# A change to a kernel

A Trainium2 kernel in raw Bass. Each change is traced through the code before it is run; then its result is given, and at the end why.

## The inputs

The reference program's inputs, by name, type and shape:

~~~text
x: float32 [8, 64, 192, 192]
L0_conv_gn1_w: float32 [64]
L0_conv_gn1_b: float32 [64]
L0_conv_afno_w1: float32 [2, 4, 16, 16]
L0_conv_afno_b1: float32 [2, 4, 16]
L0_conv_afno_w2: float32 [2, 4, 16, 16]
L0_conv_afno_b2: float32 [2, 4, 16]
L0_conv_gn2_w: float32 [64]
L0_conv_gn2_b: float32 [64]
L0_conv_fe_w: float32 [64, 64]
L0_conv_fe_b: float32 [64]
L0_conv_g1_w: float32 [128, 64]
L0_conv_g1_b: float32 [128]
L0_conv_bn1_g: float32 [128]
L0_conv_bn1_b: float32 [128]
L0_conv_bn1_rm: float32 [128]
L0_conv_bn1_rv: float32 [128]
L0_conv_ca_w1: float32 [8, 128]
L0_conv_ca_b1: float32 [8]
L0_conv_ca_w2: float32 [128, 8]
L0_conv_ca_b2: float32 [128]
L0_conv_g2_w: float32 [64, 128]
L0_conv_g2_b: float32 [64]
L0_conv_bn2_g: float32 [64]
L0_conv_bn2_b: float32 [64]
L0_conv_bn2_rm: float32 [64]
L0_conv_bn2_rv: float32 [64]
L0_conv_g3_w: float32 [16, 64]
L0_conv_g3_b: float32 [16]
L0_conv_shared_w: float32 [2, 64, 64]
L0_conv_shared_b: float32 [2, 64]
L0_conv_expert_w: float32 [16, 64, 64]
L0_conv_expert_b: float32 [16, 64]
~~~

## The kernel

This version passes the check below. Parts that the changes do not touch are left out, as marked.

~~~python
from contextlib import ExitStack
import numpy as np
import concourse.bass as bass
from concourse import mybir
F32 = mybir.dt.float32
F32R = mybir.dt.float32r
I32 = mybir.dt.int32
ALU = mybir.AluOpType
ACT = mybir.ActivationFunctionType
AX = mybir.AxisListType
B, C, H, W = 8, 64, 192, 192
MODES = 32
NB = 4
BS = C // NB
E, TOPK = 16, 4
GROUPS = 8
GC = C // GROUPS
NPIX = H * W
EPS = 1e-5
P = 128
HH = H // 2
HW2 = HH * W
NM = MODES * MODES
KR = 2 * MODES
CG = 8
NG = C // CG
XT = 2 * CG * W
SLOTS = 4
UROW = 4
UPIX = UROW * W
UNITS = HH // UROW
BODY = 4
BODIES = UNITS // BODY
LROW = 2 * UROW
LPIX = LROW * W
BANK = 512
PAIR = 2 * BANK
STEP = 2 * PAIR
STEPS = HW2 // STEP
PAIRS = 2 * STEPS
OPEN = 16
TEMPERATURE = 2.0
LOG2E = float(np.log2(np.e))
CQ = CG // 2
GROUPS3 = PAIRS // 3
PARTS = UNITS + 2 * GROUPS3
LAG = BODY
CHAIN, GATE_CHAIN = 24, 17
def constants():
# ... lines 50 to 59 left out
    iy = np.tile(iy.reshape(KR, 2 * H), (2, 1))
    twice = np.where(k == 0, 1.0, 2.0)[:, None] / H
    ix = np.stack([cos.T * twice, -sin.T * twice], axis=1)
    ix = np.concatenate([ix[0::2], ix[1::2]]).reshape(KR, W)
    ix = np.tile(ix, (2, 1))
# ... lines 65 to 75 left out
    eye = np.eye(P)
    top = (c < C)[:, None]
    e = np.arange(E)
    before = np.tile((e[None, :] < e[:, None]).reshape(1, E * E), (P, 1))
    slot = np.tile(np.repeat(np.arange(TOPK), E)[None, :], (P, 1))
    index = np.tile(e[None, :], (P, 1))
# ... lines 82 to 85 left out
def block_diagonal(a):
    n, m = a.shape
    out = np.zeros((2 * n, 2 * m), a.dtype)
    out[:n, :m] = a
    out[n:, m:] = a
    return out
def laid_out(i):
    g = {k.removeprefix("L0_conv_"): np.asarray(v) for k, v in i.items()}
    def twice(v):
        return np.tile(v.reshape(-1, 1), (2, 1))
    def afno(w):
        full = np.zeros((2, C, 2, C), w.dtype)
        for n in range(NB):
            s = slice(n * BS, (n + 1) * BS)
            full[0, s, 0, s] = w[0, n]
            full[0, s, 1, s] = w[1, n]
            full[1, s, 0, s] = w[1, n]
            full[1, s, 1, s] = w[0, n]
        return full.reshape(P, P)
    experts = np.zeros((E, P, P + 1), g["expert_w"].dtype)
    for e in range(E):
        experts[e, :, :P] = block_diagonal(g["expert_w"][e].T)
        experts[e, :, P] = np.tile(g["expert_b"][e], 2)
# ... lines 109 to 114 left out
    return dict(
# ... lines 116 to 119 left out
        p_g1=np.tile(g["g1_w"].T, (2, 1)), p_ca1=g["ca_w1"].T, p_ca2=g["ca_w2"].T, p_g2=g["g2_w"].T,
        p_g3=g["g3_w"].T, p_g3b=np.tile(g["g3_b"].reshape(1, E), (P, 1)), p_experts=experts,
# ... lines 122 to 124 left out
def build(nc, d, out):
    ctx = ExitStack()
    with ctx:
        def sb(name, shape, dt=F32):
            return ctx.enter_context(nc.sbuf_tensor(name, shape, dt))
        def sem(name):
            return ctx.enter_context(nc.semaphore(name))
        g_dram = nc.dram_tensor("g_scratch", [B, 2, KR, C, HH], F32, kind="Internal").ap()
        big_h = sb("big_h", [P, HW2])
        big_f = sb("big_f", [P, HW2])
        g_all = sb("g_all", [P, C, HH])
        g_row = sb("g_row", [P, 2, UROW, C])
        y_buf = sb("y_buf", [P, 2, PAIR])
        con = {name: sb("c_" + name, [P, width]) for name, width in
               (("ix", W), ("top", 1), ("before", E * E), ("slot", TOPK * E), ("index", E))}
        par = {name: sb("w_" + name, [rows, width]) for name, rows, width in
               (("cols", P, 21), ("fe", P, P), ("g1", P, P), ("ca1", P, E // 2), ("ca2", E // 2, P), ("g2", P, C),
                ("g3", C, E), ("g3b", P, E))}
        scale2 = sb("scale2", [P, B])
        fe_b = sb("fe_b", [P, P])
        febias = sb("febias", [P, B])
        alpha = sb("alpha", [P, B])
        sh_hi, sh_lo = sb("sh_hi", [P, 2, P], F32R), sb("sh_lo", [P, 2, P], F32R)
        sel_hi, sel_lo = sb("sel_hi", [P, TOPK, P], F32R), sb("sel_lo", [P, TOPK, P], F32R)
        ones = sb("ones", [P, 1])
        mhalf = sb("mhalf", [P, 2])
        twos = sb("twos", [P, TOPK])
        bn = sb("bn", [P, 12])
        gf_parts = sb("gf_parts", [P, UNITS])
        gt = sb("gt", [P, 16])
        sc = sb("sc", [P, E])
        rank = sb("rank", [P, E])
        pick = sb("pick", [P, TOPK, E])
        picked = sb("picked", [P, TOPK, E])
        val = sb("val", [P, TOPK])
# ... lines 160 to 162 left out
        idxf = sb("idxf", [P, TOPK])
        idx = sb("idx", [P, TOPK], I32)
        def sharing(shapes):
            with ExitStack() as lent:
                return [lent.enter_context(nc.sbuf_tensor(name, shape, F32)) for name, shape in shapes]
        h2_wide, = sharing([("h2_wide", [C, P])])
        cmp_a, cmp_b = sharing([("cmp_a", [P, E, E]), ("cmp_b", [P, E, E])])
        w_sel = sb("w_sel", [P, TOPK, P + 1])
        first = {"by": (HH, 2 * KR), "bx": (HH, 4 * KR), "iy": (P, 2 * H), "grp_top": (P, P), "grp_all": (P, P),
                 "eye": (P, P)}
        first_par = {"sh0": (P, P), "sh1": (P, P), "w1": (P, P), "w2": (P, P)}
        views = sharing([("c_" + n, list(v)) for n, v in first.items()] + [("w_" + n, list(v)) for n, v in first_par.items()]
                        + [("sq_cg", [HH, 2, C]), ("sq_dup", [HH, 2, C]), ("st", [P, 32])])
        con.update(zip(first, views))
        par.update(zip(first_par, views[len(first):]))
        sq_cg, sq_dup, st = views[-3:]
        f_hi, f_lo = sb("f_hi", [P, 2, PAIR], F32R), sb("f_lo", [P, 2, PAIR], F32R)
        ps = ctx.enter_context(nc.psum_tensor("ps", [P, 8, BANK], F32))
        xt = [big_h[0:HH, s * XT:(s + 1) * XT].rearrange("p (h c x) -> p h c x", h=2, c=CG) for s in range(SLOTS)]
        sq = [big_h[0:HH, (SLOTS + n) * XT:(SLOTS + n + 1) * XT].rearrange("p (h c x) -> p h c x", h=2, c=CG) for n in range(2)]
        g_st = g_all[:, :, :].rearrange("p c y -> p (c y)").rearrange("p (n r y) -> p n r y", r=2, y=H)
        tt = big_f[0:HH, 0:2 * KR * C].rearrange("p (h k c) -> p h k c", h=2, k=KR)
        o = 2 * KR * C
        xk_modes = big_f[:, o:o + NM].rearrange("p (k c) -> p k c", c=C)
        x_modes, h_modes, o1, s_modes, tmp1, st_modes = (big_f[:, o + n * NM:o + (n + 1) * NM] for n in range(2, 8))
        t_sb = [big_f[:, o + (8 + n) * NM:o + (8 + n) * NM + CQ * W].rearrange("p (c x) -> p c x", x=W) for n in range(2)]
        wgt_s, wgt_x = y_buf[:, 0, :], y_buf[:, 1, :]
        st_v = st_modes.rearrange("p (k c) -> p k c", c=C)
        s_first, s_const = sem("first_const_loaded"), sem("const_loaded")
        s_setup, s_bnvar, s_bnrstd = sem("setup_chain"), sem("bn_var_ready"), sem("bn_rstd_ready")
        s_ready, s_half = sem("setup_done"), sem("powers_of_setup_ready")
        s_passed, s_gfree = sem("wait_passed"), sem("g_staging_free")
        s_xt = [sem(f"xt_loaded{s}") for s in range(SLOTS)]
        s_gst = [sem(f"g_stored{half}") for half in range(2)]
        s_f1, s_t, s_tr, s_tt = sem("f1_done"), sem("t_written"), sem("t_turned"), sem("turned_written")
        s_square = sem("squared")
        s_f2, s_xk, s_x = sem("f2_done"), sem("xk_written"), sem("x_done")
        s_stat, s_sums, s_var, s_rstd = sem("stats_ready"), sem("sums_done"), sem("variance_ready"), sem("rstd_ready")
        s_hm, s_w1, s_o1, s_w2, s_s = sem("h_modes_ready"), sem("w1_done"), sem("o1_written"), sem("w2_done"), sem("s_written")
        s_st, s_stw, s_g, s_gw = sem("st_done"), sem("st_written"), sem("g_done"), sem("g_written")
        s_nb2, s_fs, s_spec, s_chain = sem("shift2_ready"), sem("fe_shift_done"), sem("batch_modes_done"), sem("dve_chain")
        s_xl = [sem(f"x_loaded{s}") for s in range(2)]
        s_gall, s_grow, s_par = sem("g_loaded"), sem("g_rows_written"), sem("batch_weights_ready")
        s_srow, s_h, s_fe, s_feat = sem("s_rows_done"), sem("h_written"), sem("fe_done"), sem("feats_written")
        s_sh, s_shy, s_sacc = sem("shared_done"), sem("shared_gelu_done"), sem("shared_added")
        s_mm, s_ga, s_gd = sem("gate_matmul_done"), sem("gate_act_done"), sem("gate_dve_done")
        s_expo, s_pow = sem("exponents_ready"), sem("powers_written")
        s_gchain, s_idx, s_wsel = sem("gate_chain"), sem("indices_ready"), sem("experts_loaded")
        s_hi, s_lo = sem("feats_high_part_written"), sem("feats_low_part_written")
        s_whi, s_wlo = sem("experts_high_part_written"), sem("experts_low_part_written")
        s_ex, s_exy, s_eacc, s_store = sem("expert_done"), sem("expert_gelu_done"), sem("expert_added"), sem("out_stored")
        block = ctx.enter_context(nc.Block())
        x_y = d["x"].rearrange("b (g c) (h y) w -> (b g) h y c w", g=NG, h=2)
        x_c = d["x"].rearrange("b c (h y) w -> b h c (y w)", h=2)
        out_c = out.rearrange("b c (h y) w -> b h c (y w)", h=2)
        FIRST = ("by", "eye")
        CONSTS = (len(con) - len(FIRST) + len(par) + 2) * 16
        col = lambda n: par["cols"][:, n:n + 1]
        def alone(eng):
            eng.sem_inc(s_passed, 1)
        @block.sync
        def _(sp):
# ... lines 225 to 236 left out
            def load_x(b, l, s):
                for h in range(2):
                    sp.dma_start(big_h[h * C:(h + 1) * C, bass.ds(l * LPIX, LPIX)],
                                 x_c[bass.ds(b, 1), h, :, bass.ds(l * LPIX, LPIX)].rearrange("b c n -> (b c) n"))\
                      .then_inc(s_xl[s], 16)
            def load_g(b, part):
                c = slice(part * C // 2, (part + 1) * C // 2)
                for h in range(2):
                    sp.dma_start(g_all[h * KR:(h + 1) * KR, c], g_dram[bass.ds(b, 1), h, :, c].rearrange("b m c y -> (b m) c y"))\
                      .then_inc(s_gall, 16)
            def store(b, n):
                sp.wait_ge(s_eacc, OPEN + (b * PAIRS + (n + 1) * 2) * TOPK)
                alone(sp)
                sp.wait_ge(s_store, 16 * OPEN + (b * STEPS + n) * 32)
                alone(sp)
                for h in range(2):
                    sp.dma_start(out_c[bass.ds(b, 1), h, :, bass.ds(n * STEP, STEP)].rearrange("b c n -> (b c) n"),
                                 big_h[h * C:(h + 1) * C, bass.ds(n * STEP, STEP)]).then_inc(s_store, 16)
            def batch(b, last):
                with sp.Fori(1, BODIES) as r:
                    for l in range(2):
                        sp.wait_ge(s_h, OPEN + b * UNITS + (r - 1) * BODY + 2 * l + 2)
                        alone(sp)
                        load_x(b, r * 2 + l, l)
                sp.wait_ge(s_idx, b + 1)
                alone(sp)
                for k in range(TOPK):
                    e = sp.value_load(idx[0:1, k:k + 1], min_val=0, max_val=E - 1)
                    sp.dma_start(w_sel[:, k], d["p_experts"][bass.ds(e, 1)].rearrange("e p n -> (e p) n")).then_inc(s_wsel, 16)
                for n in range(2):
                    store(b, n)
                if not last:
                    sp.wait_ge(s_grow, (b + 1) * UNITS)
                    alone(sp)
                    for part in range(2):
                        load_g(b + 1, part)
                    sp.wait_ge(s_store, 16 * OPEN + (b * STEPS + 2) * 32)
                    alone(sp)
                    for l in range(2):
                        load_x(b + 1, l, l)
# ... lines 277 to 291 left out
        def _(pe):
# ... lines 293 to 300 left out
            def f1(b, q):
                s = q % SLOTS
                pe.wait_ge(s_xt[s], (b * 2 + q // SLOTS + 1) * 32)
                pe.wait_ge(s_t, OPEN + b * NG + q)
                alone(pe)
                for c2 in range(CQ // 2):
                    for h in range(2):
                        for cq in range(2):
                            c = cq * CQ + 2 * c2
                            i = mm(ps[cq * KR:(cq + 1) * KR, c2, 0:2 * W], con["by"][:, h * KR:(h + 1) * KR],
                                   xt[s][:, h, c:c + 2, :].rearrange("p c x -> p (c x)"), start=(h == 0), stop=(h == 1))
                i.then_inc(s_f1, 1)
            def turn(b, q):
                pe.wait_ge(s_t, OPEN + b * NG + q + 1)
                pe.wait_ge(s_tt, OPEN + b * NG + q)
                for xc in range(2):
                    for c in range(CQ):
                        i = nc.tensor.transpose(ps[0:HH, 2 + xc, c * P:(c + 1) * P], t_sb[q % 2][:, c, xc * HH:(xc + 1) * HH],
                                                con["eye"][:, :])
                i.then_inc(s_tr, 1)
            def modes(b, tiles):
                def tile(q):
                    if tiles and q < NG:
                        f1(b + 1, q)
                    if tiles and q >= 1:
                        turn(b + 1, q - 1)
# ... lines 327 to 351 left out
                pe.wait_ge(s_stat, 3 * b + 2)
                mm(ps[:, 6, 2:4], con["grp_top"][:, :], st[:, 0:2], start=True, stop=True).then_inc(s_sums, 1)
                tile(2)
                pe.wait_ge(s_hm, b + 1)
# ... lines 356 to 378 left out
                for g in range(8):
                    if g == 1:
                        tile(6)
                        pe.wait_ge(s_stat, 3 * b + 3)
                        mm(ps[:, 6, 0:2], con["grp_all"][:, :], st[:, 16:18], start=True, stop=True).then_inc(s_sums, 1)
                        tile(7)
                        pe.wait_ge(s_nb2, b + 1)
                        mm(ps[:, 6, 4:5], par["fe"][:, :], st[:, 20:21], start=True, stop=True).then_inc(s_fs, 1)
                        tile(8)
                        pe.wait_ge(s_spec, OPEN + b + 1)
# ... lines 389 to 408 left out
            def srows(b, u, j):
                pe.wait_ge(s_grow, b * UNITS + u + 1)
                pe.wait_ge(s_h, OPEN + b * UNITS + u)
                alone(pe)
                for r in range(UROW):
                    for h in range(2):
                        k = slice(h * C, (h + 1) * C)
                        i = mm(ps[k, r // 2, (r % 2) * W:(r % 2 + 1) * W], g_row[k, j % 2, r, :], con["ix"][k, :],
                               start=True, stop=True)
                i.then_inc(s_srow, 1)
            def fe(b, u):
                pe.wait_ge(s_h, OPEN + b * UNITS + u + 1)
                pe.wait_ge(s_feat, OPEN + b * UNITS + u)
                for half in range(2):
                    i = mm(ps[:, 2 + half, 0:2 * W], fe_b[:, :], big_h[:, bass.ds(u * UPIX + half * 2 * W, 2 * W)],
                           start=True, stop=True)
                i.then_inc(s_fe, 1)
            def conv(bank, w_hi, w_lo, slot, n):
                for w, f, part in ((w_lo, f_hi, 0), (w_hi, f_lo, 1), (w_hi, f_hi, 2)):
                    for half in range(2):
                        i = mm(ps[:, bank + half, 0:n], w, f[:, slot, half * n:(half + 1) * n], start=(part == 0), stop=(part == 2))
                return i
            def shared(b, u, j, convs=(0, 1)):
                pe.wait_ge(s_lo, b * PARTS + u + 1)
                alone(pe)
                for k in convs:
                    pe.wait_ge(s_shy, OPEN + (b * UNITS + u - 1) * 2 + k + 1)
                    conv(4 + 2 * k, sh_hi[:, k, :], sh_lo[:, k, :], j % 2, 2 * W).then_inc(s_sh, 1)
            def expert(b, g, j):
                if j < 2:
                    pe.wait_ge(s_lo, b * PARTS + UNITS + 2 * g + j + 1)
                    alone(pe)
                for k in range(TOPK):
                    pe.wait_ge(s_exy, OPEN + (b * PAIRS + 3 * g + j - 1) * TOPK + k + 1)
                    if j < 2:
                        i = conv(2 * k, sel_hi[:, k, :], sel_lo[:, k, :], j, BANK)
                    else:
                        for half in range(2):
                            i = mm(ps[:, 2 * k + half, :], w_sel[:, k, 0:P],
                                   big_f[:, bass.ds((3 * g + j) * PAIR + half * BANK, BANK)], start=True, stop=True)
                    i.then_inc(s_ex, 1)
            pe.wait_ge(s_gw, OPEN + B * 8)
            with pe.Fori(0, B) as b:
                pe.wait_ge(s_par, b + 1)
                pe.wait_ge(s_exy, OPEN + b * PAIRS * TOPK)
                for u in range(LAG):
                    srows(b, u, u)
                    if u:
                        fe(b, u - 1)
                with pe.Fori(LAG // BODY, BODIES) as r:
                    for j in range(BODY):
                        srows(b, r * BODY + j, j)
                        fe(b, r * BODY + j - 1)
                        shared(b, r * BODY + j - LAG, j)
                fe(b, UNITS - 1)
                u = UNITS - LAG
                shared(b, u, u, (0,))
                pe.wait_ge(s_gd, 2 * b + 1)
                mm(ps[:, 0, 0:1], par["g1"][:, :], gt[:, 0:1], start=True, stop=True).then_inc(s_mm, 1)
                shared(b, u, u, (1,))
                pe.wait_ge(s_ga, 4 * b + 1)
                mm(ps[0:E // 2, 0, 1:2], par["ca1"][:, :], gt[:, 1:2], start=True, stop=True).then_inc(s_mm, 1)
                shared(b, u + 1, u + 1, (0,))
                pe.wait_ge(s_ga, 4 * b + 2)
                mm(ps[:, 0, 2:3], par["ca2"][:, :], gt[0:E // 2, 2:3], start=True, stop=True).then_inc(s_mm, 1)
                shared(b, u + 1, u + 1, (1,))
                pe.wait_ge(s_gd, 2 * b + 2)
                mm(ps[0:C, 0, 3:4], par["g2"][:, :], gt[:, 4:5], start=True, stop=True).then_inc(s_mm, 1)
                shared(b, u + 2, u + 2, (0,))
                pe.wait_ge(s_ga, 4 * b + 4)
                mm(ps[:, 0, 8:8 + E], h2_wide[:, :], par["g3"][:, :], start=True, stop=True).then_inc(s_mm, 1)
                shared(b, u + 2, u + 2, (1,))
                shared(b, u + 3, u + 3)
                pe.wait_ge(s_wlo, b + 1)
                pe.wait_ge(s_shy, OPEN + (b + 1) * UNITS * 2)
                alone(pe)
                with pe.Fori(0, GROUPS3) as g:
                    for j in range(3):
                        expert(b, g, j)
        @block.scalar
        def _(act):
            a = nc.scalar.activation
            act.sem_inc(s_t, OPEN)
            act.sem_inc(s_tt, OPEN)
            act.sem_inc(s_gw, OPEN)
            act.sem_inc(s_feat, OPEN)
            act.sem_inc(s_shy, OPEN)
            act.sem_inc(s_exy, OPEN)
            def t_out(b, q):
                act.wait_ge(s_f1, OPEN + b * NG + q + 1)
                act.wait_ge(s_tr, OPEN + b * NG + q - 1)
                a(t_sb[q % 2].rearrange("p (a c) x -> p a (c x)", a=2), ps[:, 0:2, 0:2 * W], ACT.Copy).then_inc(s_t, 1)
            def turned_out(b, q):
                act.wait_ge(s_tr, OPEN + b * NG + q + 1)
                act.wait_ge(s_f2, OPEN + b)
                for xc in range(2):
                    src = ps[0:HH, 2 + xc, :].rearrange("p (c u k) -> p k u c", c=CQ, u=2)
                    dst = tt[:, xc, :, q * CG:(q + 1) * CG].rearrange("p k (u c) -> p k u c", u=2)
                    i = a(dst, src, ACT.Copy)
                i.then_inc(s_tt, 1)
            def modes(b, tiles):
                def tile(q):
                    if tiles and q < NG:
                        t_out(b + 1, q)
                    if tiles and q >= 1:
                        turned_out(b + 1, q - 1)
# ... lines 515 to 523 left out
                act.wait_ge(s_st, b + 1)
                a(st_modes.rearrange("p (a n) -> p a n", a=2), ps[:, 4:6, :], ACT.Copy).then_inc(s_stw, 1)
                tile(5)
                act.wait_ge(s_gfree, OPEN + b)
# ... lines 528 to 546 left out
            def feats(b, u):
                act.wait_ge(s_fe, b * UNITS + u + 1)
                a(big_f[:, bass.ds(u * UPIX, UPIX)].rearrange("p (a n) -> p a n", a=2), ps[:, 2:4, 0:2 * W], ACT.Gelu,
                  bias=gt[:, 10:11], accum_out=gf_parts[:, bass.ds(u, 1)]).then_inc(s_feat, 1)
            def unit_high(b, u, j):
                act.wait_ge(s_feat, OPEN + b * UNITS + u + 1)
                act.wait_ge(s_sh, OPEN + (b * UNITS + u - 1) * 2)
                alone(act)
                a(f_hi[:, j % 2, 0:UPIX], big_f[:, bass.ds(u * UPIX, UPIX)], ACT.Copy).then_inc(s_hi, 1)
            def pair_high(b, g, j):
                act.wait_ge(s_ex, OPEN + (b * PAIRS + 3 * g - 2 + j) * TOPK)
                a(f_hi[:, j, :], big_f[:, bass.ds((3 * g + j) * PAIR, PAIR)], ACT.Copy).then_inc(s_hi, 1)
            def shared_gelu(b, u, convs=(0, 1)):
                for k in convs:
                    act.wait_ge(s_sh, OPEN + (b * UNITS + u) * 2 + k + 1)
                    act.wait_ge(s_sacc, OPEN + (b * UNITS + u - 1) * 2 + k + 1)
                    a(y_buf[:, k, 0:UPIX].rearrange("p (a n) -> p a n", a=2), ps[:, 4 + 2 * k:6 + 2 * k, 0:2 * W], ACT.Gelu,
                      bias=col(SB0 + k)).then_inc(s_shy, 1)
            def expert_gelu(b, p):
                for k in range(TOPK):
                    act.wait_ge(s_ex, OPEN + (b * PAIRS + p) * TOPK + k + 1)
                    act.wait_ge(s_eacc, OPEN + (b * PAIRS + p) * TOPK + k - 1)
                    a(y_buf[:, k % 2, :].rearrange("p (a n) -> p a n", a=2), ps[:, 2 * k:2 * k + 2, :], ACT.Gelu,
                      bias=w_sel[:, k, P:P + 1]).then_inc(s_exy, 1)
            act.wait_ge(s_spec, OPEN + B)
            with act.Fori(0, B) as b:
                act.wait_ge(s_par, b + 1)
                act.wait_ge(s_eacc, OPEN + b * PAIRS * TOPK)
                for u in range(LAG - 1):
                    feats(b, u)
                unit_high(b, 0, 0)
                with act.Fori(LAG // BODY, BODIES) as r:
                    for j in range(BODY):
                        feats(b, r * BODY + j - 1)
                        unit_high(b, r * BODY + j - LAG + 1, j + 1)
                        shared_gelu(b, r * BODY + j - LAG)
                feats(b, UNITS - 1)
                u = UNITS - LAG
                unit_high(b, u + 1, u + 1)
                shared_gelu(b, u, (0,))
                act.wait_ge(s_mm, 5 * b + 1)
                a(gt[:, 1:2], ps[:, 0, 0:1], ACT.Gelu, bias=bn[:, 1:2], scale=bn[:, 2:3]).then_inc(s_ga, 1)
                shared_gelu(b, u, (1,))
                act.wait_ge(s_mm, 5 * b + 2)
                a(gt[0:E // 2, 2:3], ps[0:E // 2, 0, 1:2], ACT.Gelu, bias=par["cols"][0:E // 2, CAB1:CAB1 + 1])\
                    .then_inc(s_ga, 1)
                unit_high(b, u + 2, u + 2)
                shared_gelu(b, u + 1)
                act.wait_ge(s_mm, 5 * b + 4)
                a(gt[0:C, 5:6], ps[0:C, 0, 3:4], ACT.Gelu, bias=bn[0:C, 5:6], scale=bn[0:C, 4:5]).then_inc(s_ga, 1)
                act.wait_ge(s_ga, 4 * b + 3)
                a(h2_wide[:, :], con["before"][0:C, 0:P], ACT.Identity, bias=gt[0:C, 5:6], scale=0.0).then_inc(s_ga, 1)
                unit_high(b, u + 3, u + 3)
                shared_gelu(b, u + 2)
                pair_high(b, 0, 0)
                act.wait_ge(s_wsel, (b + 1) * TOPK * 16)
                a(sel_hi[:, :, :], w_sel[:, :, 0:P], ACT.Copy).then_inc(s_whi, 1)
                shared_gelu(b, u + 3)
                pair_high(b, 0, 1)
                act.wait_ge(s_sacc, OPEN + (b + 1) * UNITS * 2)
                alone(act)
                def group(g, last):
                    for j in range(3):
                        expert_gelu(b, 3 * g + j)
                        if j < 2 and not last:
                            pair_high(b, g + 1, j)
                with act.Fori(0, GROUPS3 - 1) as g:
# ... lines 614 to 616 left out
        def _(pool):
# ... lines 618 to 624 left out
            nc.gpsimd.memset(twos[:, :], 2.0)
            nc.gpsimd.memset(mhalf[:, :], -0.5).then_inc(s_half, 1)
            pool.sem_inc(s_gfree, OPEN)
            pool.wait_ge(s_half, 1)
            pool.wait_ge(s_bnvar, 1)
            nc.gpsimd.tensor_tensor(bn[:, 8:10], bn[:, 6:8], mhalf[:, :], ALU.pow).then_inc(s_bnrstd, 1)
            with pool.Fori(0, B) as b:
                pool.wait_ge(s_var, 2 * b + 1)
                nc.gpsimd.tensor_tensor(st[:, 6:7], st[:, 5:6], mhalf[:, 0:1], ALU.pow).then_inc(s_rstd, 1)
                pool.wait_ge(s_var, 2 * b + 2)
                nc.gpsimd.tensor_tensor(st[:, 25:26], st[:, 24:25], mhalf[:, 0:1], ALU.pow).then_inc(s_rstd, 1)
                for half in range(2):
                    n = slice(half * 8, half * 8 + 8)
# ... lines 638 to 647 left out
            def rows(b, u, j):
                pool.wait_ge(s_srow, OPEN + b * UNITS + u - 1)
                nc.gpsimd.tensor_copy(g_row[:, j % 2], g_all[:, :, bass.ds(u * UROW, UROW)].rearrange("p c y -> p y c"))\
                    .then_inc(s_grow, 1)
            with pool.Fori(0, B) as b:
# ... lines 653 to 657 left out
                pool.wait_ge(s_expo, 2 * b + 1)
                nc.gpsimd.tensor_tensor(gt[:, 13:14], twos[:, 0:1], gt[:, 3:4], ALU.pow).then_inc(s_pow, 1)
                pool.wait_ge(s_expo, 2 * b + 2)
                nc.gpsimd.tensor_tensor(ex[:, :], twos[:, :], expo[:, :], ALU.pow).then_inc(s_pow, 1)
        @block.vector
        def _(dve):
            v = nc.vector
            stt, ts, tt_ = v.scalar_tensor_tensor, v.tensor_scalar, v.tensor_tensor
            MUL, ADD, SUB = ALU.mult, ALU.add, ALU.subtract
            def chained(semaphore, base):
                count = [0]
                def link(ins):
                    count[0] += 1
                    ins.then_inc(semaphore, 1)
                    dve.wait_ge(semaphore, base + count[0])
                return link, count
# ... lines 674 to 678 left out
            def s_(n):
                return st[:, n:n + 1]
            MEAN, MEANSQ = float(H) / (GC * NPIX), 1.0 / (GC * NPIX)
            def squares(b, q):
                s = q % SLOTS
                dve.wait_ge(s_xt[s], (b * 2 + q // SLOTS + 1) * 32)
                dve.wait_ge(s_square, OPEN + b * NG + q - 1)
                for h in range(2):
                    for c in range(CG):
                        i = v.tensor_tensor_reduce(out=sq[q % 2][:, h, c, :], in0=xt[s][:, h, c, :], in1=xt[s][:, h, c, :], scale=1.0,
                                                   scalar=0.0, op0=MUL, op1=ADD, accum_out=sq_cg[:, h, q * CG + c:q * CG + c + 1])
                i.then_inc(s_square, 1)
            def modes(b, tiles):
                link, n_chain = chained(s_chain, b * CHAIN)
                def tile(q):
                    if tiles:
                        squares(b + 1, q)
                dve.wait_ge(s_square, OPEN + (b + 1) * NG)
                tt_(sq_dup[:, 0, :], sq_cg[:, 0, :], sq_cg[:, 1, :], ADD)
                tt_(sq_dup[:, 1, :], sq_cg[:, 0, :], sq_cg[:, 1, :], ADD).then_inc(s_stat, 1)
                dve.wait_ge(s_stat, 3 * b + 1)
                tile(0)
# ... lines 701 to 711 left out
                link(stt(s_(4), s_(2), s_(2), s_(3), MUL, SUB))
                ts(s_(5), s_(4), -1.0, EPS, MUL, ADD).then_inc(s_var, 1)
                dve.wait_ge(s_rstd, 2 * b + 1)
                link(tt_(s_(7), s_(6), col(GN1W), MUL))
# ... lines 716 to 718 left out
                link(ts(h_modes, x_modes, s_(7), None, MUL))
                stt(h_modes[0:C, 0:1], st[0:C, 9:10], -float(H), h_modes[0:C, 0:1], MUL, ADD).then_inc(s_hm, 1)
                tile(3)
                dve.wait_ge(s_w2, b + 1)
                link(ts(s_modes.rearrange("p (a n) -> p a n", a=2), ps[:, 6:8, :], col(AB2), None, ADD))
                stt(s_modes[0:C, 0:1], st[0:C, 9:10], -float(H), s_modes[0:C, 0:1], MUL, ADD).then_inc(s_s, 1)
                dve.wait_ge(s_s, b + 1)
                tile(4)
# ... lines 727 to 736 left out
                link(stt(s_(14), x_modes[:, 0:1], s_(8), s_modes[:, 0:1], MUL, ADD))
                tt_(s_(17), s_(14), top, MUL).then_inc(s_stat, 1)
                tile(5)
                dve.wait_ge(s_sums, 3 * b + 3)
                link(ts(s_(21), ps[:, 6, 1:2], MEAN, None, MUL))
                link(ts(s_(22), ps[:, 6, 0:1], MEANSQ, None, MUL))
                link(stt(s_(23), s_(21), s_(21), s_(22), MUL, SUB))
                ts(s_(24), s_(23), -1.0, EPS, MUL, ADD).then_inc(s_var, 1)
                dve.wait_ge(s_rstd, 2 * b + 2)
                link(tt_(s_(26), s_(25), col(GN2W), MUL))
                stt(s_(20), s_(21), s_(26), col(GN2B), MUL, SUB).then_inc(s_nb2, 1)
                link(v.tensor_copy(scale2[:, bass.ds(b, 1)], s_(26)))
                dve.wait_ge(s_fs, b + 1)
                stt(febias[:, bass.ds(b, 1)], ps[:, 6, 4:5], -1.0, col(FEB), MUL, ADD).then_inc(s_spec, 1)
                dve.wait_ge(s_spec, OPEN + b + 1)
                assert n_chain[0] == CHAIN, n_chain
                tile(6)
                tile(7)
            for q in range(NG):
                squares(0, q)
            dve.wait_ge(s_const, CONSTS)
            link, _n = chained(s_setup, 0)
            link(v.memset(ones[:, :], 1.0))
            for k in range(2):
                link(v.tensor_copy(sh_hi[:, k, :], par[f"sh{k}"][:, :]))
                link(tt_(sh_lo[:, k, :], par[f"sh{k}"][:, :], sh_hi[:, k, :], SUB))
            for w in ("w1", "w2"):
                q = par[w][C:P, 0:C]
                link(ts(q, q, -1.0, None, MUL))
            link(ts(bn[:, 6:7], col(BN1RV), EPS, None, ADD))
            link(ts(bn[:, 7:8], col(BN2RV), EPS, None, ADD))
            v.tensor_copy(bn[:, 10:11], bn[:, 6:7]).then_inc(s_bnvar, 1)
            dve.wait_ge(s_bnrstd, 1)
            link(tt_(bn[:, 0:1], bn[:, 8:9], col(BN1G), MUL))
            link(tt_(bn[:, 1:2], col(G1B), col(BN1RM), SUB))
            link(stt(bn[:, 1:2], bn[:, 1:2], bn[:, 0:1], col(BN1B), MUL, ADD))
            link(ts(bn[:, 2:3], bn[:, 0:1], 1.0 / NPIX, None, MUL))
            link(tt_(bn[:, 4:5], bn[:, 9:10], col(BN2G), MUL))
            link(tt_(bn[:, 5:6], col(G2B), col(BN2RM), SUB))
            link(stt(bn[:, 5:6], bn[:, 5:6], bn[:, 4:5], col(BN2B), MUL, ADD))
            ts(bn[:, 3:4], col(CAB2), -2.0 * LOG2E, None, MUL).then_inc(s_ready, 1)
            with dve.Fori(0, B - 1) as b:
                modes(b, True)
            modes(B - 1, False)
            def h_unit(b, u, l, s):
                dve.wait_ge(s_xl[s], (b * BODIES + l + 1) * 32)
                dve.wait_ge(s_srow, OPEN + b * UNITS + u + 1)
                hv = big_h[:, bass.ds(u * UPIX, UPIX)].rearrange("p (a n) -> p a n", a=2)
                stt(hv, hv, gt[:, 11:12], ps[:, 0:2, 0:2 * W], MUL, ADD).then_inc(s_h, 1)
            def unit_low(b, u, j):
                dve.wait_ge(s_hi, b * PARTS + u + 1)
                dve.wait_ge(s_sh, OPEN + (b * UNITS + u - 1) * 2)
                tt_(f_lo[:, j % 2, 0:UPIX], big_f[:, bass.ds(u * UPIX, UPIX)], f_hi[:, j % 2, 0:UPIX], SUB).then_inc(s_lo, 1)
            def pair_low(b, g, j):
                dve.wait_ge(s_hi, b * PARTS + UNITS + 2 * g + j + 1)
                dve.wait_ge(s_ex, OPEN + (b * PAIRS + 3 * g - 2 + j) * TOPK)
                tt_(f_lo[:, j, :], big_f[:, bass.ds((3 * g + j) * PAIR, PAIR)], f_hi[:, j, :], SUB).then_inc(s_lo, 1)
            def shared_add(b, u, convs=(0, 1)):
                hv = big_h[:, bass.ds(u * UPIX, UPIX)]
                for k in convs:
                    dve.wait_ge(s_shy, OPEN + (b * UNITS + u) * 2 + k + 1)
                    dve.wait_ge(s_sacc, OPEN + (b * UNITS + u) * 2 + k)
                    stt(hv, y_buf[:, k, 0:UPIX], 0.5, hv, MUL, ADD).then_inc(s_sacc, 1)
            def expert_add(b, p):
                hv = big_h[:, bass.ds(p * PAIR, PAIR)]
                for k in range(TOPK):
                    dve.wait_ge(s_exy, OPEN + (b * PAIRS + p) * TOPK + k + 1)
                    dve.wait_ge(s_eacc, OPEN + (b * PAIRS + p) * TOPK + k)
                    stt(hv, y_buf[:, k % 2, :], gate[:, k:k + 1], hv, MUL, ADD).then_inc(s_eacc, 1)
            with dve.Fori(0, B) as b:
                link, n_chain = chained(s_gchain, b * GATE_CHAIN)
                v.tensor_copy(gt[:, 10:11], febias[:, bass.ds(b, 1)])
                v.tensor_copy(gt[:, 11:12], alpha[:, bass.ds(b, 1)])
                link(v.tensor_copy(gt[:, 12:13], scale2[:, bass.ds(b, 1)]))
                ts(fe_b[:, :], par["fe"][:, :], gt[:, 12:13], None, MUL).then_inc(s_par, 1)
                for u in range(LAG):
                    h_unit(b, u, u // BODY, u % BODY // 2)
                unit_low(b, 0, 0)
                with dve.Fori(LAG // BODY, BODIES) as r:
                    for j in range(BODY):
                        h_unit(b, r * BODY + j, r, j // 2)
                        unit_low(b, r * BODY + j - LAG + 1, j + 1)
                        shared_add(b, r * BODY + j - LAG)
                u = UNITS - LAG
                dve.wait_ge(s_feat, OPEN + (b + 1) * UNITS)
                v.tensor_reduce(gt[:, 0:1], gf_parts[:, :], AX.X, ADD).then_inc(s_gd, 1)
                unit_low(b, u + 1, u + 1)
                shared_add(b, u, (0,))
                shared_add(b, u, (1,))
                unit_low(b, u + 2, u + 2)
                dve.wait_ge(s_mm, 5 * b + 3)
                ts(gt[:, 3:4], ps[:, 0, 2:3], -2.0 * LOG2E, bn[:, 3:4], MUL, ADD).then_inc(s_expo, 1)
                dve.wait_ge(s_pow, 2 * b + 1)
                link(ts(gt[:, 14:15], gt[:, 13:14], 1.0, None, ADD))
                link(v.reciprocal(gt[:, 15:16], gt[:, 14:15]))
                tt_(gt[:, 4:5], gt[:, 1:2], gt[:, 15:16], MUL).then_inc(s_gd, 1)
                shared_add(b, u + 1)
                dve.wait_ge(s_mm, 5 * b + 5)
                link(tt_(sc[:, :], ps[:, 0, 8:8 + E], par["g3b"][:, :], ADD))
                s_j = sc[:, :].rearrange("p (a j) -> p a j", a=1).to_broadcast([P, E, E])
                s_e = sc[:, :].rearrange("p (e a) -> p e a", a=1).to_broadcast([P, E, E])
                link(tt_(cmp_a[:, :, :], s_j, s_e, ALU.is_gt))
                link(tt_(cmp_b[:, :, :], s_j, s_e, ALU.is_equal))
                link(tt_(cmp_b[:, :, :], cmp_b[:, :, :], con["before"][:, :].rearrange("p (e j) -> p e j", e=E), MUL))
                link(tt_(cmp_a[:, :, :], cmp_a[:, :, :], cmp_b[:, :, :], ADD))
                link(v.tensor_reduce(rank[:, :], cmp_a[:, :, :], AX.X, ADD))
                over_k = lambda t: t.rearrange("p (a e) -> p a e", a=1).to_broadcast([P, TOPK, E])
                link(tt_(pick[:, :, :], con["slot"][:, :].rearrange("p (k e) -> p k e", k=TOPK), over_k(rank[:, :]),
                         ALU.is_equal))
                link(tt_(picked[:, :, :], pick[:, :, :], over_k(con["index"][:, :]), MUL))
                link(v.tensor_reduce(idxf[:, :], picked[:, :, :], AX.X, ADD))
                ts(idx[:, :], idxf[:, :], float(E - 1), None, ALU.min).then_inc(s_idx, 1)
                link(tt_(picked[:, :, :], pick[:, :, :], over_k(sc[:, :]), MUL))
                link(v.tensor_reduce(val[:, :], picked[:, :, :], AX.X, ADD))
                ts(expo[:, :], val[:, :], val[:, 0:1], LOG2E / TEMPERATURE, SUB, MUL).then_inc(s_expo, 1)
                unit_low(b, u + 3, u + 3)
                shared_add(b, u + 2)
                pair_low(b, 0, 0)
                dve.wait_ge(s_whi, b + 1)
                tt_(sel_lo[:, :, :], w_sel[:, :, 0:P], sel_hi[:, :, :], SUB).then_inc(s_wlo, 1)
                shared_add(b, u + 3)
                dve.wait_ge(s_pow, 2 * b + 2)
                link(v.tensor_reduce(gt[:, 7:8], ex[:, :], AX.X, ADD))
                link(v.reciprocal(gt[:, 8:9], gt[:, 7:8]))
                link(ts(gate[:, :], ex[:, :], gt[:, 8:9], None, MUL))
                assert n_chain[0] == GATE_CHAIN, n_chain
                pair_low(b, 0, 1)
                alone(dve)
                def group(g, last):
                    for j in range(3):
                        expert_add(b, 3 * g + j)
                        if j < 2 and not last:
                            pair_low(b, g + 1, j)
                with dve.Fori(0, GROUPS3 - 1) as g:
                    group(g, False)
                group(GROUPS3 - 1, True)
def kernel(**inputs):
    import concourse.bacc as bacc
    from concourse.bass_utils import run_bass_kernel_spmd
    nc = bacc.Bacc("TRN2", target_bir_lowering=False, num_devices=1)
    arrays = {k: np.ascontiguousarray(a) for k, a in {**laid_out(inputs), **constants()}.items()}
    d = {k: nc.dram_tensor(k, a.shape, mybir.dt.from_np(a.dtype), kind="ExternalInput").ap() for k, a in arrays.items()}
    out = nc.dram_tensor("out", (B, C, H, W), F32, kind="ExternalOutput").ap()
    build(nc, d, out)
    r = run_bass_kernel_spmd(nc, [arrays], core_ids=[0])
    return r.results[0]["out"]
~~~

## The check

Each version is built for the chip and then run in the instruction-level simulator with its race detector on. The run must end, and the outputs must be finite and agree with the reference within bounds. A version can fail by a data race, a semaphore race, a deadlock, NaN or inf, wrong values, a read of memory that it has not written, or a refusal by the build. The simulator fills memory that was never written with NaN and refuses most reads of bytes that still belong to an earlier tile.

## Change 1, to the kernel above

~~~diff
--- before.py
+++ after.py
@@ -136,18 +136,16 @@
         g_row = sb("g_row", [P, 2, UROW, C])
         y_buf = sb("y_buf", [P, 2, PAIR])
         con = {name: sb("c_" + name, [P, width]) for name, width in
-               (("ix", W), ("top", 1), ("before", E * E), ("slot", TOPK * E), ("index", E))}
+               (("ix", W), ("before", E * E), ("slot", TOPK * E), ("index", E))}
         par = {name: sb("w_" + name, [rows, width]) for name, rows, width in
                (("cols", P, 21), ("fe", P, P), ("g1", P, P), ("ca1", P, E // 2), ("ca2", E // 2, P), ("g2", P, C),
                 ("g3", C, E), ("g3b", P, E))}
-        scale2 = sb("scale2", [P, B])
+        scale2 = sb("scale2", [P, B + 1])
         fe_b = sb("fe_b", [P, P])
-        febias = sb("febias", [P, B])
-        alpha = sb("alpha", [P, B])
+        febias = sb("febias", [P, B + 1])
+        alpha = sb("alpha", [P, B + 1])
         sh_hi, sh_lo = sb("sh_hi", [P, 2, P], F32R), sb("sh_lo", [P, 2, P], F32R)
         sel_hi, sel_lo = sb("sel_hi", [P, TOPK, P], F32R), sb("sel_lo", [P, TOPK, P], F32R)
-        ones = sb("ones", [P, 1])
-        mhalf = sb("mhalf", [P, 2])
         twos = sb("twos", [P, TOPK])
         bn = sb("bn", [P, 12])
         gf_parts = sb("gf_parts", [P, UNITS])
@@ -169,13 +167,13 @@
         cmp_a, cmp_b = sharing([("cmp_a", [P, E, E]), ("cmp_b", [P, E, E])])
         w_sel = sb("w_sel", [P, TOPK, P + 1])
         first = {"by": (HH, 2 * KR), "bx": (HH, 4 * KR), "iy": (P, 2 * H), "grp_top": (P, P), "grp_all": (P, P),
-                 "eye": (P, P)}
+                 "eye": (P, P), "top": (P, 1)}
         first_par = {"sh0": (P, P), "sh1": (P, P), "w1": (P, P), "w2": (P, P)}
         views = sharing([("c_" + n, list(v)) for n, v in first.items()] + [("w_" + n, list(v)) for n, v in first_par.items()]
-                        + [("sq_cg", [HH, 2, C]), ("sq_dup", [HH, 2, C]), ("st", [P, 32])])
+                        + [("sq_cg", [HH, 2, C]), ("sq_dup", [HH, 2, C]), ("st", [P, 32]), ("ones", [P, 1]), ("mhalf", [P, 2])])
         con.update(zip(first, views))
         par.update(zip(first_par, views[len(first):]))
-        sq_cg, sq_dup, st = views[-3:]
+        sq_cg, sq_dup, st, ones, mhalf = views[-5:]
         f_hi, f_lo = sb("f_hi", [P, 2, PAIR], F32R), sb("f_lo", [P, 2, PAIR], F32R)
         ps = ctx.enter_context(nc.psum_tensor("ps", [P, 8, BANK], F32))
         xt = [big_h[0:HH, s * XT:(s + 1) * XT].rearrange("p (h c x) -> p h c x", h=2, c=CG) for s in range(SLOTS)]
@@ -207,7 +205,7 @@
         s_sh, s_shy, s_sacc = sem("shared_done"), sem("shared_gelu_done"), sem("shared_added")
         s_mm, s_ga, s_gd = sem("gate_matmul_done"), sem("gate_act_done"), sem("gate_dve_done")
         s_expo, s_pow = sem("exponents_ready"), sem("powers_written")
-        s_gchain, s_idx, s_wsel = sem("gate_chain"), sem("indices_ready"), sem("experts_loaded")
+        s_gchain, s_idx, s_wsel = sem("gate_chain"), sem("indices_ready"), [sem(f"expert{k}_loaded") for k in range(TOPK)]
         s_hi, s_lo = sem("feats_high_part_written"), sem("feats_low_part_written")
         s_whi, s_wlo = sem("experts_high_part_written"), sem("experts_low_part_written")
         s_ex, s_exy, s_eacc, s_store = sem("expert_done"), sem("expert_gelu_done"), sem("expert_added"), sem("out_stored")
@@ -262,7 +260,7 @@
                 alone(sp)
                 for k in range(TOPK):
                     e = sp.value_load(idx[0:1, k:k + 1], min_val=0, max_val=E - 1)
-                    sp.dma_start(w_sel[:, k], d["p_experts"][bass.ds(e, 1)].rearrange("e p n -> (e p) n")).then_inc(s_wsel, 16)
+                    sp.dma_start(w_sel[:, k], d["p_experts"][bass.ds(e, 1)].rearrange("e p n -> (e p) n")).then_inc(s_wsel[k], 16)
                 for n in range(2):
                     store(b, n)
                 if not last:
@@ -439,6 +437,12 @@
                     pe.wait_ge(s_lo, b * PARTS + UNITS + 2 * g + j + 1)
                     alone(pe)
                 for k in range(TOPK):
+                    if j == 0:
+                        pe.wait_ge(s_wlo, b * TOPK + k + 1)
+                        alone(pe)
+                    if j == 0 and k == 2:
+                        pe.wait_ge(s_shy, OPEN + (b + 1) * UNITS * 2)
+                        alone(pe)
                     pe.wait_ge(s_exy, OPEN + (b * PAIRS + 3 * g + j - 1) * TOPK + k + 1)
                     if j < 2:
                         i = conv(2 * k, sel_hi[:, k, :], sel_lo[:, k, :], j, BANK)
@@ -449,10 +453,12 @@
                     i.then_inc(s_ex, 1)
             pe.wait_ge(s_gw, OPEN + B * 8)
             with pe.Fori(0, B) as b:
-                pe.wait_ge(s_par, b + 1)
-                pe.wait_ge(s_exy, OPEN + b * PAIRS * TOPK)
+                pe.wait_ge(s_exy, OPEN + b * PAIRS * TOPK - 3)
                 for u in range(LAG):
                     srows(b, u, u)
+                    if u == 0:
+                        pe.wait_ge(s_par, b + 1)
+                        pe.wait_ge(s_exy, OPEN + b * PAIRS * TOPK)
                     if u:
                         fe(b, u - 1)
                 with pe.Fori(LAG // BODY, BODIES) as r:
@@ -479,9 +485,6 @@
                 mm(ps[:, 0, 8:8 + E], h2_wide[:, :], par["g3"][:, :], start=True, stop=True).then_inc(s_mm, 1)
                 shared(b, u + 2, u + 2, (1,))
                 shared(b, u + 3, u + 3)
-                pe.wait_ge(s_wlo, b + 1)
-                pe.wait_ge(s_shy, OPEN + (b + 1) * UNITS * 2)
-                alone(pe)
                 with pe.Fori(0, GROUPS3) as g:
                     for j in range(3):
                         expert(b, g, j)
@@ -571,9 +574,9 @@
             act.wait_ge(s_spec, OPEN + B)
             with act.Fori(0, B) as b:
                 act.wait_ge(s_par, b + 1)
-                act.wait_ge(s_eacc, OPEN + b * PAIRS * TOPK)
                 for u in range(LAG - 1):
                     feats(b, u)
+                act.wait_ge(s_eacc, OPEN + b * PAIRS * TOPK)
                 unit_high(b, 0, 0)
                 with act.Fori(LAG // BODY, BODIES) as r:
                     for j in range(BODY):
@@ -592,15 +595,14 @@
                     .then_inc(s_ga, 1)
                 unit_high(b, u + 2, u + 2)
                 shared_gelu(b, u + 1)
+                unit_high(b, u + 3, u + 3)
                 act.wait_ge(s_mm, 5 * b + 4)
                 a(gt[0:C, 5:6], ps[0:C, 0, 3:4], ACT.Gelu, bias=bn[0:C, 5:6], scale=bn[0:C, 4:5]).then_inc(s_ga, 1)
                 act.wait_ge(s_ga, 4 * b + 3)
                 a(h2_wide[:, :], con["before"][0:C, 0:P], ACT.Identity, bias=gt[0:C, 5:6], scale=0.0).then_inc(s_ga, 1)
-                unit_high(b, u + 3, u + 3)
-                shared_gelu(b, u + 2)
+                shared_gelu(b, u + 2, (0,))
                 pair_high(b, 0, 0)
-                act.wait_ge(s_wsel, (b + 1) * TOPK * 16)
-                a(sel_hi[:, :, :], w_sel[:, :, 0:P], ACT.Copy).then_inc(s_whi, 1)
+                shared_gelu(b, u + 2, (1,))
                 shared_gelu(b, u + 3)
                 pair_high(b, 0, 1)
                 act.wait_ge(s_sacc, OPEN + (b + 1) * UNITS * 2)
@@ -757,6 +759,8 @@
             dve.wait_ge(s_const, CONSTS)
             link, _n = chained(s_setup, 0)
             link(v.memset(ones[:, :], 1.0))
+            for t in (alpha, febias, scale2):
+                v.memset(t[:, B:B + 1], 0.0)
             for k in range(2):
                 link(v.tensor_copy(sh_hi[:, k, :], par[f"sh{k}"][:, :]))
                 link(tt_(sh_lo[:, k, :], par[f"sh{k}"][:, :], sh_hi[:, k, :], SUB))
@@ -791,6 +795,17 @@
                 dve.wait_ge(s_hi, b * PARTS + UNITS + 2 * g + j + 1)
                 dve.wait_ge(s_ex, OPEN + (b * PAIRS + 3 * g - 2 + j) * TOPK)
                 tt_(f_lo[:, j, :], big_f[:, bass.ds((3 * g + j) * PAIR, PAIR)], f_hi[:, j, :], SUB).then_inc(s_lo, 1)
+            def sel_parts(b, k):
+                dve.wait_ge(s_wsel[k], (b + 1) * 16)
+                v.tensor_copy(sel_hi[:, k, :], w_sel[:, k, 0:P]).then_inc(s_whi, 1)
+                dve.wait_ge(s_whi, b * TOPK + k + 1)
+                tt_(sel_lo[:, k, :], w_sel[:, k, 0:P], sel_hi[:, k, :], SUB).then_inc(s_wlo, 1)
+            def batch_parameters(b):
+                v.tensor_copy(gt[:, 10:11], febias[:, bass.ds(b, 1)])
+                v.tensor_copy(gt[:, 11:12], alpha[:, bass.ds(b, 1)])
+                return v.tensor_copy(gt[:, 12:13], scale2[:, bass.ds(b, 1)])
+            def fe_weights():
+                ts(fe_b[:, :], par["fe"][:, :], gt[:, 12:13], None, MUL).then_inc(s_par, 1)
             def shared_add(b, u, convs=(0, 1)):
                 hv = big_h[:, bass.ds(u * UPIX, UPIX)]
                 for k in convs:
@@ -803,12 +818,11 @@
                     dve.wait_ge(s_exy, OPEN + (b * PAIRS + p) * TOPK + k + 1)
                     dve.wait_ge(s_eacc, OPEN + (b * PAIRS + p) * TOPK + k)
                     stt(hv, y_buf[:, k % 2, :], gate[:, k:k + 1], hv, MUL, ADD).then_inc(s_eacc, 1)
+            batch_parameters(0).then_inc(s_gchain, 1)
+            dve.wait_ge(s_gchain, 1)
+            fe_weights()
             with dve.Fori(0, B) as b:
-                link, n_chain = chained(s_gchain, b * GATE_CHAIN)
-                v.tensor_copy(gt[:, 10:11], febias[:, bass.ds(b, 1)])
-                v.tensor_copy(gt[:, 11:12], alpha[:, bass.ds(b, 1)])
-                link(v.tensor_copy(gt[:, 12:13], scale2[:, bass.ds(b, 1)]))
-                ts(fe_b[:, :], par["fe"][:, :], gt[:, 12:13], None, MUL).then_inc(s_par, 1)
+                link, n_chain = chained(s_gchain, 1 + b * GATE_CHAIN)
                 for u in range(LAG):
                     h_unit(b, u, u // BODY, u % BODY // 2)
                 unit_low(b, 0, 0)
@@ -830,7 +844,8 @@
                 link(ts(gt[:, 14:15], gt[:, 13:14], 1.0, None, ADD))
                 link(v.reciprocal(gt[:, 15:16], gt[:, 14:15]))
                 tt_(gt[:, 4:5], gt[:, 1:2], gt[:, 15:16], MUL).then_inc(s_gd, 1)
-                shared_add(b, u + 1)
+                unit_low(b, u + 3, u + 3)
+                shared_add(b, u + 1, (0,))
                 dve.wait_ge(s_mm, 5 * b + 5)
                 link(tt_(sc[:, :], ps[:, 0, 8:8 + E], par["g3b"][:, :], ADD))
                 s_j = sc[:, :].rearrange("p (a j) -> p a j", a=1).to_broadcast([P, E, E])
@@ -849,17 +864,22 @@
                 link(tt_(picked[:, :, :], pick[:, :, :], over_k(sc[:, :]), MUL))
                 link(v.tensor_reduce(val[:, :], picked[:, :, :], AX.X, ADD))
                 ts(expo[:, :], val[:, :], val[:, 0:1], LOG2E / TEMPERATURE, SUB, MUL).then_inc(s_expo, 1)
-                unit_low(b, u + 3, u + 3)
+                shared_add(b, u + 1, (1,))
                 shared_add(b, u + 2)
+                sel_parts(b, 0)
                 pair_low(b, 0, 0)
-                dve.wait_ge(s_whi, b + 1)
-                tt_(sel_lo[:, :, :], w_sel[:, :, 0:P], sel_hi[:, :, :], SUB).then_inc(s_wlo, 1)
-                shared_add(b, u + 3)
+                sel_parts(b, 1)
+                shared_add(b, u + 3, (0,))
+                sel_parts(b, 2)
+                shared_add(b, u + 3, (1,))
+                sel_parts(b, 3)
                 dve.wait_ge(s_pow, 2 * b + 2)
                 link(v.tensor_reduce(gt[:, 7:8], ex[:, :], AX.X, ADD))
                 link(v.reciprocal(gt[:, 8:9], gt[:, 7:8]))
                 link(ts(gate[:, :], ex[:, :], gt[:, 8:9], None, MUL))
+                link(batch_parameters(b + 1))
                 assert n_chain[0] == GATE_CHAIN, n_chain
+                fe_weights()
                 pair_low(b, 0, 1)
                 alone(dve)
                 def group(g, last):
~~~

### Trace

1. The diff, hunk by hunk.
 - `top`, `ones` and `mhalf` move into the `sharing` views. `scale2`, `febias` and `alpha` gain a column B.
 - `s_wsel` becomes four semaphores, one per expert slot; SP increments `s_wsel[k]`.
 - PE `expert`: at `j == 0`, a wait on `s_wlo` per k, and at k = 2 a wait on `s_shy`. The block that held both before the loop goes.
 - PE batch start: `s_exy` wait lowered by 3, with `s_par` and the full wait after `srows(b, 0)`.
 - ACT: the `s_eacc` wait moves behind the first three `feats`. `unit_high(u + 3)` moves earlier. `shared_gelu(u + 2)` splits around `pair_high(b, 0, 0)`. The `s_wsel` wait and the `sel_hi` copy go.
 - DVE: three memsets, `sel_parts`, `batch_parameters` and `fe_weights` at the end of each batch, and reordered `unit_low`/`shared_add`.

2. Shared views. The views now total 512+1024+1536+3·512+4+4·512+512+512+128+4+8 = 7824 bytes. They start where `f_hi` (2·1024·4 = 8192 bytes) later lies. Does `f_hi` overwrite `mhalf` or `top` while still needed? ACT begins its second phase after `act.wait_ge(s_spec, OPEN + B)`. In the last call of `modes`, DVE raises `s_spec` last, after `s_rstd`, which Pool raises on its last read of `mhalf`, and after the printed `top` read. `twos` stays outside. Readers of `ones` are in lines left out. `zip(first, views)` takes seven names and `views[-5:]` matches the five appended. `len(con)` is still 11, so `CONSTS` is unchanged.

3. Column B. `batch_parameters(b + 1)` at b = 7 reads column 8. `v.memset(t[:, B:B + 1], 0.0)` writes it, and later DVE increments followed by waits on this FIFO engine cover those memsets. The index is in bounds.

4. Early parameters. `gt[:, 10:11]` is read by ACT `feats`, `fe_b` by PE `fe`. The new writes come after `dve.wait_ge(s_feat, OPEN + (b + 1) * UNITS)`, so all 24 units have finished with both. `s_par` becomes 1 before the loop and b + 2 at the end of batch b; readers wait for b + 1. The chain has base `1 + b * GATE_CHAIN`; one link left the front and one came in at the end, so it still counts 17.

5. PE batch start. `OPEN + b * PAIRS * TOPK - 3` means the last pair's k = 0 GELU is done, which frees banks 0 and 1. `srows(b, 0)` writes just those banks. `fe(b, 0)`, into banks 2 and 3, follows the full wait. At b = 0 the value is 13, and the opening increment gives 16.

6. ACT `s_eacc` delay. `feats(b, 0)` waits for `s_fe`; PE `fe` waits for `s_h`; DVE `h_unit` comes behind all `expert_add` of batch b − 1. The order therefore still holds through another path, and `big_f` has no open reader there.

7. Experts' weights. ACT no longer waits for `s_wsel`, yet it reads `bias=w_sel[:, k, P:P + 1]`. It first waits for `s_ex` of k, PE k waited for `s_wlo >= b * TOPK + k + 1`, and DVE raised that after `s_wsel[k] >= (b + 1) * 16`. One DMA feeds each semaphore per batch, so only its own 16 meets the wait. `sel_hi` via `v.tensor_copy` uses the same form as `sh_hi`. At k = 2 the `s_shy` wait frees banks 4 to 7; banks 0 to 3 were released by the gate and `feats`.

8. Deadlock in the tail, u = 20. DVE now waits in `unit_low(b, 23)` for `s_hi`, which ACT posts after `shared_gelu(21)`. That needs `shared_add(20)`, already done, and PE `shared(21, (1,))`, which precedes PE's wait for `s_gd`. ACT then needs `s_mm` 5b+4; PE gets `s_gd` 2b+2, raised by DVE before its `unit_low(23)`. `shared_gelu(22, (0,))` needs `s_sacc` of unit 21 k = 0, added before DVE's `s_mm` 5b+5 wait. `shared_gelu(22, (1,))` needs k = 1, added after the gate chain, which does not need that GELU. No cycle appears.

9. Moved `unit_high(23)` writes `f_hi` slot 1. It waits for `s_sh >= OPEN + (b * UNITS + 22) * 2`, both convolutions of unit 21, the earlier reader of slot 1. Closed by that wait.

10. The split `shared_gelu`. ACT now runs `shared_gelu(b, u + 2, (0,))`, `pair_high(b, 0, 0)`, `shared_gelu(b, u + 2, (1,))`. `pair_high(b, 0, 0)` writes `f_hi[:, 0, :]`, 1024 columns of slot 0. Who still reads slot 0? PE `shared(b, 22, 22, ...)` calls `conv(..., j % 2, 2 * W)` with j = 22, so slot 0, and it does so twice: k = 0 and k = 1. PE's order is k = 0, wait `s_ga` 4b+4, the `g3` matmul, then `shared(b, u + 2, u + 2, (1,))`.

11. Does a wait put the write after k = 1's reads? Take b = 0.
 - `shared_gelu(22, (0,))` waits for `s_sh >= 16 + 44 + 0 + 1 = 61`. Conv k = 0 of unit 22 brings 61; conv k = 1 brings 62.
 - Its other wait, `s_sacc >= 16 + 42 + 0 + 1 = 59`, is an add of unit 21 and says nothing of PE's unit 22.
 - `pair_high` waits for `s_ex >= (0 - 2) * TOPK`, below zero at b = 0; for later b it names experts of batch b − 1.
 - The `s_ga` increment runs from ACT to PE and so orders nothing in the needed direction.
 Before the change, `shared_gelu(b, u + 2)` ran whole and waited for 62 first. That wait now follows the write.

12. So ACT may overwrite columns 0 to 767 of `f_hi` slot 0 while PE streams the same columns as `f_hi` operands for parts 0 and 2 of conv k = 1. The engines synchronise only through semaphores, as the Trainium skill's architecture overview states, and none joins these two. It recurs in every batch.

13. The DVE partner: `pair_low(b, 0, 0)` writes `f_lo` slot 0 after `shared_add(22)` with both k, whose `s_shy` implies `s_sh` 62. It is ordered. `pair_high(b, 0, 1)` follows the whole of `shared_gelu(23)`, so slot 1 is ordered too.

14. Weighing. The space, parameter, semaphore and deadlock questions closed. One fault remains: the ACT write of `f_hi` slot 0 against PE's second convolution of unit 22, unordered on every schedule. Wrong values could follow from it, but the race detector should meet the unordered pair first. The forecast is a data race.

Verdict before the run: it fails with a data race (chance of passing: 4 in 100).

### Result

The version failed with a data race.

~~~text
RaceCondition: Single-core race (core 0)
WRITE(f_hi) without proper synchronization with prior op READ(f_hi) which is PE instruction #2761, but this WRITE is only synchronized with PE instructions through #2754.
Prior Instruction I-1908 :  PE Matmult out=[dt.float32@ps_set+3584:[[4096, 128], [1, 384]]] in=[dt.float32r@f_hi_set+384:[[2048, 128], [1, 384]], dt.float32r@sh_hi_set+128:[[256, 128], [1, 128]]] start_tensor_calc=False stop_tensor_calc=True tile_size=(128, 128) tile_position=(0, 0)  update:S[shared_done]++1
Current Instruction I-2686 : ACT Activation wait:S[expert_done]>=R[Activation_tmp_2683] out=[dt.float32r@f_hi_set:[[2048, 128], [1, 1024]]] in=[dt.float32@big_f_set:[[18432, 128], [1, 1024]], 0, 1, 0] func=ActivationFunctionType.Copy  update:S[feats_high_part_written]++1
  Fi
~~~

## Trying a fix

Step 11 found it. I-2686 is `pair_high(b, 0, 0)`; I-1908, PE #2761, is the last matmul of unit 22's second convolution. Seven back, #2754 ends the first, before `g3`. The message is cut at "Fi". A `s_sh` wait for 62 keeps the split; restoring the old order would not.

~~~diff
--- before.py
+++ after.py
@@ -602,4 +602,6 @@
                 a(h2_wide[:, :], con["before"][0:C, 0:P], ACT.Identity, bias=gt[0:C, 5:6], scale=0.0).then_inc(s_ga, 1)
                 shared_gelu(b, u + 2, (0,))
+                act.wait_ge(s_sh, OPEN + (b * UNITS + u + 3) * 2)
+                alone(act)
                 pair_high(b, 0, 0)
                 shared_gelu(b, u + 2, (1,))
~~~

At b = 0 the wait asks for 16 + 46 = 62, which the named matmul brings. PE reaches it with unit 21's GELUs, `s_lo` for unit 22 and `s_ga` 4b+4 all posted earlier, so no cycle arises; DVE's gate chain is not involved. No memory or semaphore is added. The remaining risk is a second fault in the expert loop or at the turn of a batch, though counts and bank releases recount correctly. Chance of passing: 88 in 100.

The patched version passed the check.

The pass confirms the unordered pair and its cure, in the simulator; the patched version was not run on a chip. The split stays, and only the overlap of `pair_high(b, 0, 0)` with that convolution and with the `g3` matmul before it goes; placing it after `shared_gelu(b, u + 2, (1,))` would also order it. "DVE's gate chain is not involved" is too broad: two `gate_chain` links precede `s_gd` 2b+2. `alone(act)` was not tested alone. The count 62 rests on an opening increment of `s_sh` by `OPEN`, which is in lines left out.

## Why change 1 failed

The deciding rule, that engines synchronise only through semaphores, comes from the Trainium skill's architecture overview. Before the change, the whole of `shared_gelu(b, u + 2)` stood ahead of the write, and its k = 1 wait on `s_sh` covered the second convolution's reads. A chip could also feed PE overwritten features (not run).

The trace in hindsight. The forecast before the first run was right, and steps 10 to 12 decided it.

Step 11 has one false number: it says `pair_high` "waits for `s_ex >= (0 - 2) * TOPK`, below zero at b = 0". The code has `OPEN + (b * PAIRS + 3 * g - 2 + j) * TOPK`, which is 16 - 8 = 8. The conclusion stands, since that wait names no convolution of unit 22.

Step 2 left the readers of `ones` open, as they are in left-out lines. The patched version's pass settles for the simulator the doubts on shared views, column B, early parameters and deadlock: the added lines touch none of the first three, and in this kernel, whose semaphores are only incremented and waited for with `wait_ge`, one more wait cannot remove a deadlock.

To carry over. When a write that refills a buffer is moved ahead of a wait, recount what the waits still in front of it cover, and check that every read of the old contents on another engine is ordered before the write, by one of those waits or by another path.
